# A change to a kernel

A Trainium2 kernel in Tile. Each change is traced through the code before it is run; then its result is given, and at the end why.

## The inputs

The reference program's inputs, by name, type and shape:

~~~text
x: float32 [8, 2048, 256]
adj: int32 [2048, 2048]
L0_gnn_Wq: float32 [256, 256]
L0_gnn_bq: float32 [256]
L0_gnn_Wk: float32 [256, 256]
L0_gnn_bk: float32 [256]
L0_gnn_Wv: float32 [256, 256]
L0_gnn_bv: float32 [256]
L0_gnn_Wo: float32 [256, 256]
L0_gnn_bo: float32 [256]
L0_gnn_gamma: float32 [256]
L0_gnn_beta: float32 [256]
L1_gnn_W: float32 [256, 256]
L1_gnn_a: float32 [128]
~~~

## The kernel

This version passes the check below.

~~~python
from contextlib import ExitStack
import concourse.bass as bass
import concourse.tile as tile
from concourse import mybir
from concourse.masks import make_identity
from concourse._compat import with_exitstack
F32 = mybir.dt.float32
BF16 = mybir.dt.bfloat16
I32 = mybir.dt.int32
FP8 = mybir.dt.float8e5
AF = mybir.ActivationFunctionType
ALU = mybir.AluOpType
PSUM = bass.MemoryType.PSUM
P = 128
EPS = 1e-5
GONE = -float(2**53)
NEG_MAX = -3.0e38
EDGE = 80.0
FULL = 57344.0
def bcast(ap, axis, n):
    ap = ap.unsqueeze(axis)
    shape = list(ap.shape)
    shape[axis] = n
    return ap.broadcast_to(shape)
def mean_rstd(nc, small, mv, n, tag):
    rstd = small.tile([P, n], F32, tag=tag, name=tag)
    nc.vector.tensor_scalar(rstd, mv[:, :, 1], EPS, None, ALU.add)
    nc.scalar.activation(rstd, rstd, AF.Sqrt)
    nc.vector.reciprocal(rstd, rstd)
    return rstd
def row_stats(nc, small, mv, row):
    st = small.tile([P, 6], F32, tag="st", name="st")
    nc.vector.bn_stats(st, row)
    nc.vector.bn_aggr(mv, st)
@with_exitstack
def layers(
    ctx, tc, x, adj, Wq, bq, Wk, bk, Wv, bv, Wo, bo, gamma, beta, W, a, x1, out, ident, dram, verdict
):
    nc = tc.nc
    B, N, F = x.shape
    H = 4
    DH = F // H
    QB = 512
    HALF = 2 * QB
    NQB = N // QB
    NKT = N // P
    NCH = N // 256
    NT = QB // P
    FC = F // P
    const = ctx.enter_context(tc.tile_pool(name="const_l", bufs=1))
    big = ctx.enter_context(tc.tile_pool(name="big", bufs=2))
    small = ctx.enter_context(tc.tile_pool(name="small", bufs=2))
    psum = ctx.enter_context(tc.tile_pool(name="psum", bufs=1, space=PSUM))
    ctx.enter_context(tc.manual_schedule())
    rest, used = [], [0]
    def pair(dtype=F32):
        n = QB if dtype == F32 else 2 * QB
        return psum.tile([P, 2, n], dtype, tag="big", name="big", bufs=3)
    def aux(dtype=F32):
        used[0] += 1
        return rest[0][:, 1, :] if rest else pair(dtype)[:, 0, :]
    def heads_tile(name, tag, bufs=2):
        return big.tile([P, 2, QB], F32, tag=tag, name=name, bufs=bufs)
    def load(rows, blk):
        xb = big.tile([P, NT, F], F32, tag="x", name="x", bufs=3)
        nc.sync.dma_start(xb, rows[blk * QB : (blk + 1) * QB, :].rearrange("(t p) f -> p t f", p=P))
        return xb
    def ahead(rows):
        coming = load(rows, 0)
        for blk in range(NQB):
            xb = coming
            if blk + 1 < NQB:
                coming = load(rows, blk + 1)
            yield xb
    power = const.tile([P, 1], F32, tag="power", name="power")
    nc.vector.memset(power, -0.5)
    def norms():
        rstd = small.tile([P, NKT], F32, tag="rstd", name="rstd", bufs=3)
        off = small.tile([P, NKT], F32, tag="off", name="off", bufs=3)
        return rstd, off
    def roots(mv, rstd, off, of):
        nc.gpsimd.tensor_scalar(rstd[:, of], mv[:, of, 1], EPS, None, ALU.add)
        nc.gpsimd.tensor_tensor(rstd[:, of], rstd[:, of], power.broadcast_to([P, of.stop - of.start]), ALU.pow)
        nc.gpsimd.tensor_scalar(off[:, of], mv[:, of, 0], -1.0, None, ALU.mult)
        nc.gpsimd.tensor_tensor(off[:, of], off[:, of], rstd[:, of], ALU.mult)
    def normal(xb, blk, two, norm):
        rstd, off = norm
        hs = []
        for t in (2 * two, 2 * two + 1):
            n = blk * NT + t
            h = big.tile([P, F], F32, tag="h", name="h", bufs=3)
            nc.scalar.activation(
                h, xb[:, t, :], AF.Relu, scale=rstd[:, n : n + 1], bias=off[:, n : n + 1]
            )
            hs.append(h)
        return hs
    def narrow(to, lhsT, rhs, start, stop):
        for j in range(0, P, 32):
            nc.tensor.matmul(to[j : j + 32], lhsT[:, j : j + 32], rhs, start=start, stop=stop)
    def flip(to, tile):
        nc.tensor.transpose(to, tile, ident)
    def turn(hs, two, hT):
        ps = aux().rearrange("p (t c r) -> p c t r", t=2, c=FC)
        for u in range(2):
            for c in range(FC):
                flip(ps[:, c, u, :], hs[u][:, c * P : (c + 1) * P])
        nc.scalar.copy(
            hT[:, :, two * 256 : (two + 1) * 256].rearrange("p c (t r) -> p c t r", t=2), ps
        )
    def block_turned(xb, blk, norm, hT):
        hs = normal(xb, blk, 0, norm)
        yield True
        turn(hs, 0, hT)
        hs = normal(xb, blk, 1, norm)
        yield
        turn(hs, 1, hT)
        yield
    def sides(rhs, two, hT):
        ps = aux().rearrange("p (t f) -> p t f", t=2)
        for u in range(2):
            t = 2 * two + u
            for ic in range(FC):
                narrow(
                    ps[:, u, :],
                    hT[:, ic, t * P : (t + 1) * P],
                    rhs[:, ic, :],
                    start=(ic == 0),
                    stop=(ic == FC - 1),
                )
        return ps
    aside = []
    here = [0]
    def advance():
        moved = False
        for steps_of in list(aside):
            got = next(steps_of, aside)
            if got is aside:
                aside.remove(steps_of)
            moved = moved or got is not False
            if got is None:
                break
        return moved
    def drain(until=lambda: False):
        while not until() and advance():
            pass
    limit = const.tile([P, NQB, NKT, QB], FP8, tag="limit", name="limit")
    below = const.tile([P, NQB, 2 * NT], I32, tag="below", name="below")
    made = []
    identb = const.tile([P, P], BF16, tag="identb", name="identb")
    nc.vector.tensor_copy(identb, ident)
    ones = const.tile([P, 32], F32, tag="ones", name="ones")
    nc.vector.memset(ones, 1.0)
    adj_in = [big.tile([P, 1024], I32, tag="kv", name="adj_in", bufs=12) for _ in range(3)]
    masks = big.tile([P, 2, 1024], BF16, tag="kv", name="masks", bufs=12)
    def make_limit(qb):
        parts = [(t, half) for t in range(NT) for half in range(2)]
        def fetch(k):
            t, half = parts[k]
            q0 = qb * QB + t * P
            raw = adj_in[(qb * len(parts) + k) % 3]
            nc.sync.dma_start(raw, adj[q0 : q0 + P, half * 1024 : (half + 1) * 1024])
            return raw
        def cast(k):
            m = masks[:, k % 2, :]
            nc.scalar.copy(m, raws[k])
            nc.vector.tensor_reduce(
                below[:, qb, k : k + 1], raws[k], mybir.AxisListType.X, ALU.min
            )
            return m
        raws = [fetch(k) for k in range(3)]
        yield True
        m = cast(0)
        yield True
        for k, (t, half) in enumerate(parts):
            if k + 3 < len(parts):
                raws.append(fetch(k + 3))
            ps = aux(BF16).rearrange("p (k q) -> p k q", q=P)
            for j in range(8):
                nc.tensor.transpose(ps[:, j, :], m[:, j * P : (j + 1) * P], identb)
            nc.vector.tensor_scalar(
                limit[:, qb, half * 8 : (half + 1) * 8, t * P : (t + 1) * P],
                ps, 0.0, 0.5, ALU.not_equal, ALU.subtract, saturate=False,
            )
            if k + 1 < len(parts):
                m = cast(k + 1)
            else:
                made.append(qb)
            yield
    def other_limits():
        for qb in range(1, NQB):
            yield from make_limit(qb)
    qkv, norm_of = {}, {}
    def block(b, blk, xb, following, qs, ks, vs):
        first = b and (b - 1) * NQB * NCH
        def due(*slots):
            return b == 0 or here[0] >= first + slots[blk]
        while b == 1 and len(made) < NQB:
            yield False
        while not due(0, NCH - 2, 2 * NCH - 2, 3 * NCH + 1):
            yield False
        hT = big.tile([P, FC, QB], F32, tag="hT", name="hT", bufs=1)
        yield from block_turned(xb, blk, norm_of[b], hT)
        following()
        for name in ("qkv" if blk == 2 else "kvq"):
            while not due(*{
                "k": (0, 0, 3 * NCH - 1, 3 * NCH + 1),
                "v": (0, 0, 3 * NCH + 1, 3 * NCH + 3),
                "q": (NCH - 2, 2 * NCH - 2, 3 * NCH - 2, 4 * NCH - 2),
            }[name]):
                yield False
            if name == "v":
                r = big.tile([P, NT, F], F32, tag="kv", name="v", bufs=12)
                for two in range(NT // 2):
                    nc.scalar.copy(r[:, 2 * two : 2 * two + 2, :], sides(wT["v"], two, hT))
                    if two == 1:
                        vs.append(r)
                    yield
                continue
            if name == "q":
                r = big.tile([P, FC, QB], F32, tag="q", name="qT", bufs=4)
            else:
                r = big.tile([P, FC, QB], F32, tag="kv", name="kT", bufs=12)
            for oc in range(FC):
                ps = aux()
                for ic in range(FC):
                    narrow(
                        ps,
                        wT[name][:, ic, oc * P : (oc + 1) * P],
                        hT[:, ic, :],
                        start=(ic == 0),
                        stop=(ic == FC - 1),
                    )
                nc.scalar.activation(
                    r[:, oc, :], ps, AF.Identity, bias=bcol[name][:, oc : oc + 1], scale=PART[name]
                )
                if oc == FC - 1:
                    (qs if name == "q" else ks).append(r)
                yield
    def batch(b):
        qkv[b] = ([], [], [])
        rstd, off = norm_of[b] = norms()
        mv = small.tile([P, NKT, 2], F32, tag="mv", name="mv", bufs=1)
        coming, counted, loaded = [], set(), []
        def statistics(blk, xb):
            for t in range(NT):
                row_stats(nc, small, mv[:, blk * NT + t, :], xb[:, t, :])
                if b and t % 2:
                    yield True
            roots(mv, rstd, off, slice(blk * NT, (blk + 1) * NT))
            if b:
                yield True
            counted.add(blk)
        def following():
            blk = len(loaded)
            if blk < NQB:
                xb = load(x[b], blk)
                loaded.append(blk)
                coming.append(xb)
                aside.append(statistics(blk, xb))
        following()
        if b == 0:
            following()
        yield True
        for blk in range(NQB):
            while blk not in counted:
                yield False
            yield from block(b, blk, coming.pop(0), following, *qkv[b])
    first_batch, first_limit = batch(0), make_limit(0)
    next(first_batch)
    PART = {"q": 0.5 / EDGE, "k": 1.0}
    wT = {}
    for name, w in (("q", Wq), ("k", Wk), ("v", Wv), ("o", Wo)):
        raw = big.tile([P, FC, F], F32, tag="c", name="w_raw")
        nc.sync.dma_start(raw, w.rearrange("(c p) f -> p c f", p=P))
        if name == "k":
            next(first_limit)
        if name == "o":
            got = big.tile([P, FC, F], F32, tag="c", name="w_halves")
            for oc in range(FC):
                nc.vector.tensor_copy(
                    got[:, oc, :].rearrange("p (s h d) -> p h s d", s=2, h=H),
                    raw[:, oc, :].rearrange("p (h s d) -> p h s d", s=2, h=H),
                )
            raw = got
        wT[name] = const.tile([P, FC, F], F32, tag=f"w{name}", name=f"w{name}")
        for ic in range(FC):
            ps = aux()[:, :F]
            for oc in range(FC):
                nc.tensor.transpose(
                    ps[:, oc * P : (oc + 1) * P], raw[:, oc, ic * P : (ic + 1) * P], ident
                )
            nc.scalar.copy(wT[name][:, ic, :], ps)
    bcol = {}
    for name, v in (("q", bq), ("k", bk)):
        bcol[name] = const.tile([P, FC], F32, tag=f"b{name}", name=f"b{name}")
        nc.sync.dma_start(bcol[name], v.rearrange("(c p) -> p c", p=P))
    nc.scalar.mul(bcol["q"], bcol["q"], PART["q"])
    brow = {}
    for name, v in (("o", bo), ("gamma", gamma), ("beta", beta)):
        brow[name] = const.tile([P, F], F32, tag=f"r{name}", name=f"r{name}")
        nc.sync.dma_start(brow[name], v.partition_broadcast(P))
    bv_col = small.tile([P, 2], F32, tag="bv", name="bv", bufs=1)
    for s in range(2):
        for h in range(H):
            f0 = h * DH + 32 * s
            nc.sync.dma_start(bv_col[32 * h : 32 * h + 32, s : s + 1], bv[f0 : f0 + 32].unsqueeze(1))
    spread_bv = big.tile([P, 2, P], F32, tag="h", name="spread_bv", bufs=3)
    nc.vector.tensor_copy(spread_bv, bcast(bv_col, 2, P))
    def bias():
        ps = aux()[:, :F]
        for s in range(2):
            nc.tensor.matmul(
                ps, spread_bv[:, s, :], wT["o"][:, s, :], start=(s == 0), stop=(s == 1)
            )
        nc.vector.scalar_tensor_tensor(brow["o"], ps, float(NCH), brow["o"], ALU.mult, ALU.add)
        yield
    def scores(qb, kt, hp, qs, ks):
        ps = pair()
        for hh in range(2):
            own = slice(hh * DH, (hh + 1) * DH)
            nc.tensor.matmul(
                ps[:, hh, :],
                ks[kt // NT][own, hp, (kt % NT) * P : (kt % NT + 1) * P],
                qs[qb][own, hp, :],
                start=True,
                stop=True,
            )
        e = heads_tile("E", "E", 10)
        nc.vector.scalar_tensor_tensor(
            e, ps, -0.5, bcast(limit[:, qb, kt, :], 1, 2), ALU.max, ALU.min
        )
        return e
    def exponential(e):
        nc.scalar.activation(e, e, AF.Exp, scale=0.25 * EDGE)
    def weigh(kt, part, es, vs, both, first):
        for h in range(H):
            mine = slice(h * DH + 32 * part, h * DH + 32 * part + 32)
            nc.tensor.matmul(
                both[32 * h : 32 * h + 32, part, :],
                vs[kt // NT][:, kt % NT, mine],
                es[h // 2][:, h % 2, :],
                start=first,
                stop=not first,
            )
    def add_up(es, sums):
        for h in range(H):
            nc.tensor.matmul(
                sums[32 * h : 32 * h + 32, :], ones, es[h // 2][:, h % 2, :], start=True, stop=True
            )
    def divide(sums):
        s = big.tile([P, QB], F32, tag="s", name="s", bufs=1)
        nc.scalar.copy(s, sums)
        got = small.tile([P, 16], F32, tag="sum", name="sum")
        nc.sync.dma_start(got, s[0:P:32, :].rearrange("h (j i) -> h j i", i=16))
        return got
    def spread(got):
        nc.vector.reciprocal(got, got)
        held = dram.tile([H, QB], F32, tag="inv", name="inv", bufs=3)
        nc.sync.dma_start(held.rearrange("h (j i) -> (h j) i", i=16), got)
        r = big.tile([P, QB], F32, tag="r", name="r", bufs=1)
        for h in range(H):
            nc.sync.dma_start(r[32 * h : 32 * h + 32, :], held[h, :].partition_broadcast(32))
        return r
    def accumulate(acc, both, r, first):
        to = acc if first else heads_tile("c", "c")
        for part in range(2):
            nc.vector.tensor_tensor(to[:, part, :], both[:, part, :], r, ALU.mult)
        if not first:
            nc.gpsimd.tensor_tensor(acc, acc, to, ALU.add)
    def finish(b, qb, acc):
        rstd, off = norm_of[b]
        xb = load(x[b], qb)
        n = here[0]
        while here[0] < n + 1:
            yield False
        yield True
        o = big.tile([P, NT, F], F32, tag="o", name="o")
        for t in range(NT):
            i = qb * NT + t
            nc.scalar.activation(
                o[:, t, :], xb[:, t, :], AF.Relu, scale=rstd[:, i : i + 1], bias=off[:, i : i + 1]
            )
        nc.gpsimd.tensor_tensor(o, o, bcast(brow["o"], 1, NT), ALU.add)
        yield True
        while here[0] < n + 2:
            yield False
        mv = small.tile([P, NT, 2], F32, tag="mv2", name="mv2")
        for two in range(NT // 2):
            ps = aux().rearrange("p (t f) -> p t f", t=2)
            for u in range(2):
                t = 2 * two + u
                for part in range(2):
                    narrow(
                        ps[:, u, :],
                        acc[:, part, t * P : (t + 1) * P],
                        wT["o"][:, part, :],
                        start=(part == 0),
                        stop=(part == 1),
                    )
            mine = o[:, 2 * two : 2 * two + 2, :]
            nc.vector.tensor_tensor(mine, mine, ps, ALU.add)
            yield
            for u in range(2):
                t = 2 * two + u
                row_stats(nc, small, mv[:, t, :], o[:, t, :])
        rstd2 = small.tile([P, NT], F32, tag="rstd2", name="rstd2")
        off2 = small.tile([P, NT], F32, tag="off2", name="off2")
        roots(mv, rstd2, off2, slice(0, NT))
        yield True
        n = here[0]
        while here[0] < n + 1:
            yield False
        for t in range(NT):
            nc.scalar.activation(
                o[:, t, :], o[:, t, :], AF.Identity,
                scale=rstd2[:, t : t + 1], bias=off2[:, t : t + 1],
            )
            if t == 1:
                yield True
        for k, more in enumerate((bcast(brow["gamma"], 1, NT), bcast(brow["beta"], 1, NT), xb)):
            yield True
            n = here[0]
            while here[0] < n + 1:
                yield False
            nc.gpsimd.tensor_tensor(o, o, more, ALU.add if k else ALU.mult)
        nc.gpsimd.dma_start(
            x1[b][qb * QB : (qb + 1) * QB, :].rearrange("(t p) f -> p t f", p=P), o
        )
        yield True
        n = here[0]
        while here[0] < n + 1:
            yield False
        for t in range(NT):
            row_stats(nc, small, moments[:, b, qb * NT + t, :], o[:, t, :])
        yield True
    shared = {}
    moments = const.tile([P, B, NKT, 2], F32, tag="moments", name="moments")
    least = const.tile([P, B, H], F32, tag="least", name="least")
    spans = const.tile([P, B, 2 * H], F32, tag="spans", name="spans")
    def sources_of(W, a):
        w = const.tile([P, FC, F], F32, tag="wq", name="w")
        nc.sync.dma_start(w, W.rearrange("(c p) f -> p c f", p=P))
        a_sb = big.tile([P, 4, DH], F32, tag="h", name="a", bufs=3)[:, :2, :]
        nc.sync.dma_start(a_sb, a.rearrange("(s d) -> s d", s=2).partition_broadcast(P))
        yield True
        wa = const.tile([P, FC, 32], F32, tag="wa", name="wa")
        nc.gpsimd.memset(wa, 0.0)
        for ic in range(FC):
            for s in range(2):
                prod = big.tile([P, H, DH], F32, tag="h", name="prod", bufs=3)
                nc.gpsimd.tensor_tensor(
                    prod, w[:, ic, :].rearrange("p (h d) -> p h d", h=H), bcast(a_sb[:, s, :], 1, H), ALU.mult
                )
                yield True
                nc.vector.tensor_reduce(
                    wa[:, ic, H * s : H * s + H], prod, mybir.AxisListType.X, ALU.add
                )
        shared["w"], shared["wa"] = w, wa
    def preparation(b):
        w, wa = shared["w"], shared["wa"]
        rstd, off = norms()
        roots(moments[:, b], rstd, off, slice(0, NKT))
        norm = rstd, off
        yield True
        er = const.tile([P, NQB, P], F32, tag="wv", name="er")
        hTs = []
        for blk, xb in enumerate(ahead(x1[b])):
            if blk == 0:
                yield True
            hT = big.tile([P, FC, QB], F32, tag="kv", name="hT1", bufs=12)
            yield from block_turned(xb, blk, norm, hT)
            ps = aux()[:, :P]
            for ic in range(FC):
                for c in range(NT):
                    nc.tensor.matmul(
                        ps[32 * c : 32 * c + 32, :],
                        wa[:, ic, :],
                        hT[:, ic, c * P : (c + 1) * P],
                        start=(ic == 0),
                        stop=(ic == FC - 1),
                    )
            nc.scalar.copy(er[:, blk, :], ps)
            hTs.append(hT)
            yield
        ends = small.tile([P, 2], F32, tag="ends", name="ends")
        nc.vector.tensor_reduce(ends[:, 0:1], er, mybir.AxisListType.XY, ALU.max)
        nc.vector.tensor_reduce(ends[:, 1:2], er, mybir.AxisListType.XY, ALU.min)
        held = dram.tile([2 * H, NQB, NT, P], F32, tag=f"er{b}", name=f"er{b}")
        for c in range(NT):
            nc.sync.dma_start(held[:, :, c, :], er[32 * c : 32 * c + 2 * H, :, :])
        bounds = dram.tile([P, 2], F32, tag=f"ends{b}", name=f"ends{b}")
        nc.sync.dma_start(bounds, ends)
        gm = big.tile([P, P, 2], F32, tag="h", name="gm", bufs=3)
        nc.sync.dma_start(
            gm.rearrange("p k s -> p (k s)"), bounds.rearrange("k s -> (k s)").partition_broadcast(P)
        )
        for _ in range(3):
            yield True
        top = small.tile([P, 2 * H], F32, tag="top", name="top")
        low = small.tile([P, 2 * H], F32, tag="bottom", name="bottom")
        each = gm.rearrange("p (c k) s -> p s k c", k=32)
        nc.vector.tensor_reduce(top, each[:, 0, : 2 * H, :], mybir.AxisListType.X, ALU.max)
        nc.vector.tensor_reduce(low, each[:, 1, : 2 * H, :], mybir.AxisListType.X, ALU.min)
        off_s = small.tile([P, H], F32, tag="off_s", name="off_s")
        nc.scalar.activation(off_s, top[:, :H], AF.Copy, scale=-0.8)
        off_d = small.tile([P, H], F32, tag="off_d", name="off_d")
        nc.scalar.activation(off_d, top[:, H:], AF.Copy, scale=-1.0)
        nc.gpsimd.tensor_tensor(spans[:, b, :], top, low, ALU.subtract)
        nc.gpsimd.tensor_tensor(least[:, b, :], top[:, :H], low[:, H:], ALU.add)
        yield True
        ps = aux().rearrange("p (b k) -> p b k", k=P)
        for blk in range(NQB):
            flip(ps[:, blk, :], er[:, blk, :])
        ed = ps.rearrange("p b (c k) -> p (b c) k", k=32)[:, :, H : 2 * H]
        far = small.tile([P, NKT, H], F32, tag="far", name="far")
        nc.vector.scalar_tensor_tensor(far, ed, -0.8, bcast(off_s, 1, NKT), ALU.mult, ALU.add)
        logs = small.tile([P, NKT // 2, 2, H], F32, tag="logs", name="logs", bufs=1)
        nc.vector.tensor_tensor(
            logs.rearrange("p n s h -> p (n s) h"), ed, bcast(off_d, 1, NKT), ALU.add
        )
        yield
        quot = small.tile([P, NKT // 2, H], F32, tag="quot", name="quot")
        nc.gpsimd.tensor_tensor(quot, logs[:, :, 0, :], logs[:, :, 1, :], ALU.subtract)
        nc.scalar.activation(far, far, AF.Exp)
        share = small.tile([P, NKT // 2, 2, H], F32, tag="share", name="share")
        nc.scalar.activation(share, logs, AF.Exp)
        yield True
        nc.scalar.activation(quot, quot, AF.Exp)
        for_sums = big.tile([P, NKT // 2, H, 32], F32, tag="o", name="for_sums")
        nc.scalar.copy(for_sums, bcast(share[:, :, 1, :], 3, 32))
        yield True
        while b == 0 and here[0] < (B - 1) * NQB * NCH + 3 * NCH + 4:
            yield False
        qn = []
        flat = share.rearrange("p n s h -> p (n s) h")
        for blk in range(NQB):
            q = big.tile([P, NT, F], F32, tag="kv", name="qn", bufs=12)
            for two in range(2):
                ps = sides(w, two, hTs[blk])
                n = blk * NT + 2 * two
                nc.vector.tensor_tensor(
                    q[:, 2 * two : 2 * two + 2, :].rearrange("p t (h d) -> p (t h) d", h=H),
                    ps.rearrange("p t (h d) -> p (t h) d", h=H),
                    bcast(flat[:, n : n + 2, :].rearrange("p t h -> p (t h)"), 2, DH),
                    ALU.mult,
                )
                if two == 1:
                    qn.append(q)
                if blk == NQB - 1 and two == 1:
                    shared[b] = qn, held, off_s, far, quot, for_sums
                yield
    def fill(qb):
        while here[0] < (B - 1) * NQB * NCH + qb * NCH + NCH - 1:
            yield False
        for two in range(NKT // 2):
            mine = limit[:, qb, 2 * two : 2 * two + 2, :]
            nc.scalar.activation(mine, mine, AF.Relu, scale=2.0 * FULL, saturate=False)
            yield True
    def last_batch():
        yield from batch(B - 1)
        yield from sources_of(W, a)
        yield from preparation(0)
    steps = [(b, qb, c) for b in range(B) for qb in range(NQB) for c in range(NCH)]
    aside += [first_batch, first_limit]
    for _ in range(6):
        advance()
    aside.append(bias())
    accs = {}
    def prepared(step):
        b, qb, c = step
        drain(lambda: qb in made and b in qkv and len(qkv[b][1]) > c // 2 and len(qkv[b][0]) > qb)
        qs, ks, _ = qkv[b]
        tiles = [[scores(qb, 2 * c + k, hp, qs, ks) for hp in range(2)] for k in range(2)]
        for e in tiles[0]:
            exponential(e)
        yield tiles
        for e in tiles[1]:
            exponential(e)
        added = []
        for hp in range(2):
            both = heads_tile("add", "add")
            nc.gpsimd.tensor_tensor(both, tiles[0][hp], tiles[1][hp], ALU.add)
            added.append(both)
        yield added
    weights = {}
    for n in range(-2, len(steps)):
        here[0] = n
        if n >= 0:
            b, qb, c = steps[n]
            if n == 0:
                aside.append(other_limits())
            if (qb, c) == (0, 1) and b + 1 < B:
                aside.append(batch(b + 1) if b + 2 < B else last_batch())
            if b == B - 1 and c == NCH - 2:
                aside.append(fill(qb))
            drain(lambda: len(qkv[b][2]) > c // 2)
            both = psum.tile([P, 2, QB], F32, tag="both", name="both")
            def contexts(k):
                for part in range(2):
                    weigh(2 * c + k, part, weights[n][0][k], qkv[b][2], both, k == 0)
            contexts(0)
        coming = prepared(steps[n + 2]) if n + 2 < len(steps) else iter(())
        weights[n + 2] = [next(coming, None)]
        inside = -1 <= n < len(steps) - 1
        if inside:
            sums = pair()[:, 0, :]
            add_up(weights[n + 1][1], sums)
            got = divide(sums)
        weights[n + 2].append(next(coming, None))
        if n >= 0:
            contexts(1)
            if c == 0:
                accs[qb] = heads_tile("acc", "acc")
            accumulate(accs[qb], both, r, c == 0)
            weights.pop(n)
            if c == NCH - 1:
                aside.insert(0, finish(b, qb, accs[qb]))
        if inside:
            r = spread(got)
        used[0] = 0
        late = n < 0 or qb == NQB - 1 or (qb == NQB - 2 and c > NCH - 3) or (qb == 0 and c < 4)
        for _ in range(3):
            if used[0] < (3 if n < NQB * NCH // 2 else 2 if n < NQB * NCH or late else 1):
                advance()
    inverse_most = const.tile([P, 4 * B], F32, tag="most", name="most")
    def sources(held, hp, half):
        es = []
        for hh in range(2):
            e = big.tile([P, HALF], F32, tag="add", name="es")
            nc.sync.dma_start(
                e,
                held[2 * hp + hh, 2 * half : 2 * half + 2, :, :]
                .rearrange("b c p -> (b c p)")
                .partition_broadcast(P),
            )
            es.append(e)
        return es
    def nears(es, hp, off_s):
        got = []
        for hh in range(2):
            h = 2 * hp + hh
            near = places[hh]
            nc.scalar.activation(
                near.rearrange("p b q -> p (b q)"), es[hh], AF.Exp, scale=0.8, bias=off_s[:, h : h + 1]
            )
            got.append(near)
        return got
    def clipped(jt, hp, half, near, far):
        got = []
        for hh in range(2):
            h = 2 * hp + hh
            e = heads_tile("e", "E", 10)
            nc.vector.scalar_tensor_tensor(
                e, near[hh], far[:, jt, h : h + 1], limit[:, 2 * half : 2 * half + 2, jt, :],
                ALU.max, ALU.min,
            )
            got.append(e)
        return got
    def weigh_rows(jt, hp, es, qn, acc):
        for blk in range(2):
            for q in range(4):
                nc.tensor.matmul(
                    acc[32 * q : 32 * q + 32, blk, :],
                    qn[jt // NT][:, jt % NT, hp * P + 32 * q : hp * P + 32 * q + 32],
                    es[q // 2][:, blk, :],
                    start=(jt == 0),
                    stop=(jt == NKT - 1),
                )
    def add_up_rows(m, hp, parts, for_sums, den):
        for k, ts in enumerate(parts):
            for q in range(4):
                nc.tensor.matmul(
                    den[32 * q : 32 * q + 32, :],
                    for_sums[:, m, 2 * hp + q // 2, :],
                    ts[q // 2][:, q % 2, :],
                    start=(m == 0 and k == 0),
                    stop=(m == NKT // 2 - 1 and k + 1 == len(parts)),
                )
    def mine(to, blk, hp):
        return to[blk * QB : (blk + 1) * QB, hp * P : (hp + 1) * P].rearrange("(t p) f -> p t f", p=P)
    def ending(k, cT, dT):
        b, hp, half = passes[k]
        xs = big.tile([P, 2, NT, P], F32, tag="acc", name="xh")
        for blk in range(2):
            nc.sync.dma_start(xs[:, blk, :, :], mine(x1[b], 2 * half + blk, hp))
        yield True
        ps = aux().rearrange("p (c k) -> p c k", c=NT)
        for c in range(NT):
            flip(ps[:, c, :], dT[:, c * P : (c + 1) * P])
        r = small.tile([P, 2, NT, 2], F32, tag="inverse", name="inverse")
        nc.vector.reciprocal(r, ps.rearrange("p c (h b k) -> p b c h k", h=2, b=2)[:, :, :, :, 0])
        nc.vector.tensor_reduce(
            inverse_most[:, k : k + 1], r.rearrange("p b c h -> p (b c h)"), mybir.AxisListType.X, ALU.max
        )
        yield
        for blk in range(2):
            ps = aux().rearrange("p (t f) -> p t f", t=NT)
            for t in range(NT):
                flip(ps[:, t, :], cT[:, blk, t * P : (t + 1) * P])
            both = big.tile([P, 2, NT, P], F32, tag="c", name="z")
            z, low = both[:, 0, :, :], both[:, 1, :, :]
            nc.vector.tensor_tensor(
                z.rearrange("p t (h d) -> p (t h) d", h=2),
                ps.rearrange("p t (h d) -> p (t h) d", h=2),
                bcast(r[:, blk, :, :].rearrange("p c h -> p (c h)"), 2, DH),
                ALU.mult,
            )
            yield
            xh = xs[:, blk, :, :]
            nc.scalar.activation(low, z, AF.Relu, scale=-1.0)
            nc.scalar.activation(low, low, AF.Exp, scale=-1.0)
            nc.scalar.activation(z, z, AF.Relu)
            nc.scalar.activation(xh, xh, AF.Copy, bias=-1.0)
            yield True
            nc.gpsimd.tensor_tensor(z, z, low, ALU.add)
            nc.gpsimd.tensor_tensor(xh, xh, z, ALU.add)
            yield True
            nc.sync.dma_start(mine(out[b], 2 * half + blk, hp), xh)
    LAG = 2
    places = [pair() for _ in range(3)]
    rest.append(places[2])
    passes = [(b, hp, half) for b in range(B) for hp in range(2) for half in range(2)]
    rounds = [(k, jt) for k in range(len(passes)) for jt in range(NKT)]
    drain(lambda: 0 in shared)
    following, near = {0: sources(shared[0][1], 0, 0)}, []
    def begun(k, jt):
        b, hp, half = passes[k]
        if jt == 0:
            near[:] = nears(following.pop(k), hp, shared[b][2])
        return clipped(jt, hp, half, near, shared[b][3])
    ready = [begun(*rounds[0]), begun(*rounds[1])]
    due, ts, acc, den = [], None, None, None
    for s, (k, jt) in enumerate(rounds):
        here[0] = len(steps) + s // 4
        b, hp, half = passes[k]
        qn, held, off_s, far, quot, for_sums = shared[b]
        if s + 2 < len(rounds):
            ready.append(begun(*rounds[s + 2]))
        now = ready.pop(0)
        if jt == 0:
            acc = psum.tile([P, 2, QB], F32, tag="both", name="acc1")
            if hp == half == 0 and b + 1 < B:
                aside.append(preparation(b + 1))
        if jt == (2 if k % 4 < 3 else 8) and k + 1 < len(passes):
            b1, hp1, half1 = passes[k + 1]
            drain(lambda: b1 in shared)
            following[k + 1] = sources(shared[b1][1], hp1, half1)
        weigh_rows(jt, hp, now, qn, acc)
        if jt % 2 == 0:
            ts = []
            for hh in range(2):
                t = heads_tile("t", "q", 4)
                h = 2 * hp + hh
                nc.scalar.activation(t, now[hh], AF.Copy, scale=quot[:, jt // 2, h : h + 1])
                ts.append(t)
        elif jt + 1 < NKT:
            for hh in range(2):
                nc.gpsimd.tensor_tensor(ts[hh], ts[hh], now[hh], ALU.add)
            due.append((s + LAG, jt // 2, [ts]))
        else:
            cT = big.tile([P, 2, QB], F32, tag="hT", name="cT", bufs=1)
            for blk in range(2):
                nc.scalar.copy(cT[:, blk, :], acc[:, blk, :])
            due.append((s, jt // 2, [ts, now]))
        while due and due[0][0] <= s:
            _, m, parts = due.pop(0)
            if m == 0:
                den = rest[0][:, 0, :]
            add_up_rows(m, hp, parts, for_sums, den)
        if jt == NKT - 1:
            dT = const.tile([P, QB], F32, tag="wk", name="dT")
            nc.scalar.copy(dT, den)
            aside.insert(0, ending(k, cT, dT))
        if jt != NKT - 3:
            advance()
    drain()
    bad = small.tile([P, 4], F32, tag="bad", name="bad", bufs=1)
    worst = small.tile([P, 4], F32, tag="worst", name="worst", bufs=1)
    nc.vector.tensor_reduce(worst[:, 0:1], spans, mybir.AxisListType.XY, ALU.max)
    nc.vector.tensor_reduce(worst[:, 1:2], least, mybir.AxisListType.XY, ALU.min)
    nc.vector.tensor_reduce(worst[:, 2:3], inverse_most, mybir.AxisListType.X, ALU.max)
    lowest = small.tile([P, 1], I32, tag="lowest", name="lowest", bufs=1)
    nc.vector.tensor_reduce(lowest, below, mybir.AxisListType.XY, ALU.min)
    nc.vector.tensor_copy(worst[:, 3:4], lowest)
    for k, (bound, op) in enumerate(
        ((60.0, ALU.is_gt), (-12.0, ALU.is_lt), (1e26, ALU.is_gt), (0.0, ALU.is_lt))
    ):
        nc.vector.tensor_scalar(bad[:, k : k + 1], worst[:, k : k + 1], bound, None, op)
    ps = aux()
    nc.tensor.matmul(ps[:1, :4], ones[:, 0:1], bad, start=True, stop=True)
    total = small.tile([1, 1], F32, tag="total", name="total", bufs=1)
    nc.vector.tensor_reduce(total, ps[:1, :4], mybir.AxisListType.X, ALU.add)
    nc.vector.tensor_scalar(verdict, total, 0.0, None, ALU.is_gt)
@with_exitstack
def gat_layer(ctx, tc, x1, adj, W, a, out, ident):
    nc = tc.nc
    B, N, F = out.shape
    H = 4
    D = F // H
    BLK = 512
    NB = N // BLK
    NT = BLK // P
    NI = N // P
    FC = F // P
    const = ctx.enter_context(tc.tile_pool(name="a_const", bufs=1))
    rows = ctx.enter_context(tc.tile_pool(name="a_rows", bufs=5))
    wide = ctx.enter_context(tc.tile_pool(name="a_wide", bufs=3))
    work = ctx.enter_context(tc.tile_pool(name="a_work", bufs=2))
    small = ctx.enter_context(tc.tile_pool(name="a_small", bufs=4))
    ps_big = ctx.enter_context(tc.tile_pool(name="a_ps_big", bufs=2, space=PSUM))
    ps_pj = ctx.enter_context(tc.tile_pool(name="a_ps_pj", bufs=1, space=PSUM))
    ps_o = ctx.enter_context(tc.tile_pool(name="a_ps_o", bufs=2, space=PSUM))
    def load_x(b, blk):
        xb = rows.tile([P, NT, F], F32, tag="x", name="x")
        nc.sync.dma_start(
            xb, x1[b][blk * BLK : (blk + 1) * BLK, :].rearrange("(t p) f -> p t f", p=P)
        )
        return xb
    first = [load_x(0, blk) for blk in range(NB)]
    w_sb = const.tile([P, FC, F], F32, tag="w", name="w")
    nc.sync.dma_start(w_sb, W.rearrange("(c p) f -> p c f", p=P))
    a_src = const.tile([P, 2], F32, tag="a_src", name="a_src")
    nc.vector.memset(a_src, 0.0)
    a_col = const.tile([P, 1], F32, tag="a_col", name="a_col")
    for hh in range(2):
        own = slice(hh * D, (hh + 1) * D)
        nc.sync.dma_start(a_src[own, hh : hh + 1], a[:D].unsqueeze(1))
        nc.sync.dma_start(a_col[own, :], a[D:].unsqueeze(1))
    a_dst = const.tile([P, P], F32, tag="a_dst", name="a_dst")
    nc.vector.tensor_copy(a_dst, a_col.broadcast_to([P, P]))
    mask = []
    for i in range(NI):
        raw = wide.tile([P, N], I32, tag="wide", name="adj_in")
        nc.sync.dma_start(raw, adj[i * P : (i + 1) * P, :])
        m = const.tile([P, N], BF16, tag=f"mask{i}", name=f"mask{i}")
        nc.vector.tensor_scalar(m, raw, 0.0, GONE, ALU.is_le, ALU.mult)
        mask.append(m)
    def pj():
        return ps_pj.tile([P, 1024], F32, tag="pj", name="pj")
    def project(xb):
        mv = small.tile([P, NT, 2], F32, tag="mv", name="mv", bufs=2)
        for t in range(NT):
            row_stats(nc, small, mv[:, t, :], xb[:, t, :])
        rstd = mean_rstd(nc, small, mv, NT, "rstd")
        ps = pj().rearrange("p (c f) -> p c f", c=2)
        for t in range(NT):
            h = work.tile([P, F], F32, tag="h", name="h")
            nc.vector.tensor_scalar(h, xb[:, t, :], mv[:, t, 0:1], 0.0, ALU.subtract, ALU.max)
            nc.scalar.activation(h, h, AF.Copy, scale=rstd[:, t : t + 1])
            for c in range(FC):
                nc.tensor.transpose(
                    ps[:, c, t * P : (t + 1) * P], h[:, c * P : (c + 1) * P], ident
                )
        hT = work.tile([P, FC, BLK], F32, tag="hT", name="hT", bufs=1)
        nc.scalar.copy(hT, ps)
        ps = pj().rearrange("p (t f) -> p t f", t=NT)
        for t in range(NT):
            for ic in range(FC):
                nc.tensor.matmul(
                    ps[:, t, :],
                    hT[:, ic, t * P : (t + 1) * P],
                    w_sb[:, ic, :],
                    start=(ic == 0),
                    stop=(ic == FC - 1),
                )
        qn = rows.tile([P, NT, F], F32, tag="qn", name="qn", bufs=7)
        nc.vector.tensor_copy(qn, ps)
        ps = pj().rearrange("p (c f) -> p c f", c=2)
        for oc in range(FC):
            for ic in range(FC):
                nc.tensor.matmul(
                    ps[:, oc, :],
                    w_sb[:, ic, oc * P : (oc + 1) * P],
                    hT[:, ic, :],
                    start=(ic == 0),
                    stop=(ic == FC - 1),
                )
        qT = rows.tile([P, FC, BLK], F32, tag="qT", name="qT", bufs=4)
        nc.scalar.copy(qT, ps)
        ps = pj()[:, : NT * H].rearrange("p (t h) -> p t h", h=H)
        for t in range(NT):
            for oc in range(FC):
                nc.tensor.matmul(
                    ps[:, t, 2 * oc : 2 * oc + 2],
                    qT[:, oc, t * P : (t + 1) * P],
                    a_src,
                    start=True,
                    stop=True,
                )
        es = small.tile([P, NT, H], F32, tag="es", name="es", bufs=8)
        nc.vector.tensor_scalar(es, ps, 0.8, None, ALU.mult)
        return xb, qn, qT, es
    def destinations(h, blocks):
        own = slice((h % 2) * D, (h % 2 + 1) * D)
        ed = work.tile([P, N], F32, tag="ed", name="ed")
        ed02 = work.tile([P, N], F32, tag="ed02", name="ed02")
        for two in range(NB // 2):
            ps = pj()
            for k in range(2):
                nc.tensor.matmul(
                    ps[:, k * BLK : (k + 1) * BLK],
                    a_dst[own, :],
                    blocks[2 * two + k][2][own, h // 2, :],
                    start=True,
                    stop=True,
                )
            cols = slice(two * 1024, (two + 1) * 1024)
            nc.vector.tensor_copy(ed[:, cols], ps)
            nc.scalar.activation(ed02[:, cols], ps, AF.Copy, scale=0.2)
        return ed, ed02
    def attend(h, i, ed, ed02, blocks):
        es = blocks[i // NT][3]
        e = wide.tile([P, N], F32, tag="wide", name="e")
        nc.vector.scalar_tensor_tensor(
            e, ed, es[:, i % NT, h : h + 1], ed02, ALU.add, ALU.max
        )
        top = small.tile([P, 1], F32, tag="top", name="top")
        nc.vector.tensor_tensor_reduce(
            e, e, mask[i], 1.0, NEG_MAX, ALU.add, ALU.max, top
        )
        nc.vector.tensor_scalar(top, top, -1.0, None, ALU.mult)
        return e, top
    def exponentials(e, top):
        den = small.tile([P, 1], F32, tag="den", name="den")
        nc.scalar.activation(e, e, AF.Exp, bias=top, accum_out=den)
        return den
    def turn(e):
        eT = []
        for half in range(2):
            ps = ps_big.tile([P, 8, P], F32, tag="eT", name="eT_ps")
            for k in range(8):
                j = half * 8 + k
                nc.tensor.transpose(ps[:, k, :], e[:, j * P : (j + 1) * P], ident)
            t = wide.tile([P, 8, P], F32, tag="eT", name="eT")
            nc.scalar.copy(t, ps)
            eT.append(t)
        return eT
    def weigh(h, eT, blocks):
        ps = ps_o.tile([P, D], F32, tag="o", name="o_ps")
        for j in range(NI):
            nc.tensor.matmul(
                ps,
                eT[j // 8][:, j % 8, :],
                blocks[j // NT][1][:, j % NT, h * D : (h + 1) * D],
                start=(j == 0),
                stop=(j == NI - 1),
            )
        return ps
    def finish(b, h, i, ps, den, blocks):
        r = small.tile([P, 1], F32, tag="r", name="r")
        nc.vector.reciprocal(r, den)
        lo = small.tile([P, D], F32, tag="lo", name="lo", bufs=2)
        hi = small.tile([P, D], F32, tag="hi", name="hi", bufs=2)
        nc.vector.tensor_scalar(lo, ps, r, 0.0, ALU.mult, ALU.min)
        nc.vector.tensor_scalar(hi, ps, r, 0.0, ALU.mult, ALU.max)
        nc.scalar.activation(lo, lo, AF.Exp)
        nc.gpsimd.tensor_scalar(lo, lo, -1.0, None, ALU.add)
        nc.gpsimd.tensor_tensor(hi, hi, lo, ALU.add)
        xb = blocks[i // NT][0]
        mine = xb[:, i % NT, h * D : (h + 1) * D]
        nc.gpsimd.tensor_tensor(mine, mine, hi, ALU.add)
        if h == H - 1 and i % NT == NT - 1:
            blk = i // NT
            nc.gpsimd.dma_start(
                out[b, blk * BLK : (blk + 1) * BLK, :].rearrange("(t p) f -> p t f", p=P), xb
            )
    blocks = [project(xb) for xb in first]
    steps = [(h, i) for h in range(H) for i in range(NI)]
    last = len(steps) - 1
    for b in range(B):
        eds = {0: destinations(0, blocks)}
        e, top = attend(*steps[0], *eds[0], blocks)
        den = exponentials(e, top)
        weighed = None
        following = []
        for n, (h, i) in enumerate(steps):
            if n < last:
                h1, i1 = steps[n + 1]
                e1, top1 = attend(h1, i1, *eds[h1], blocks)
            eT = turn(e)
            if n < last:
                den1 = exponentials(e1, top1)
            if n:
                finish(b, *steps[n - 1], *weighed, blocks)
            weighed = weigh(h, eT, blocks), den
            if i == NI // 2 and h + 1 < H:
                eds[h + 1] = destinations(h + 1, blocks)
            if h == H - 1 and i in (5, 9, 13) and b + 1 < B:
                following.append(project(load_x(b + 1, len(following))))
            e, den = e1, den1
        finish(b, *steps[last], *weighed, blocks)
        if b + 1 < B:
            following.append(project(load_x(b + 1, len(following))))
        blocks = following
@with_exitstack
def adj_preln_kernel(
    ctx: ExitStack,
    tc: tile.TileContext,
    x, adj, Wq, bq, Wk, bk, Wv, bv, Wo, bo, gamma, beta, W, a, out,
):
    nc = tc.nc
    B, N, F = x.shape
    const = ctx.enter_context(tc.tile_pool(name="const", bufs=1))
    dram = ctx.enter_context(tc.tile_pool(name="dram", bufs=1, space=bass.MemoryType.DRAM))
    ident = const.tile([P, P], F32, tag="ident", name="ident")
    make_identity(nc, ident)
    x1 = [dram.tile([N, F], F32, tag=f"x1_{b}", name=f"x1_{b}") for b in range(B)]
    verdict = const.tile([1, 1], I32, tag="verdict", name="verdict")
    layers(
        tc, x, adj, Wq, bq, Wk, bk, Wv, bv, Wo, bo, gamma, beta, W, a, x1, out, ident, dram, verdict
    )
    with tc.If(nc.values_load(verdict, min_val=0, max_val=1) != 0):
        gat_layer(tc, x1, adj, W, a, out, ident)
_INS = [
    "x", "adj", "L0_gnn_Wq", "L0_gnn_bq", "L0_gnn_Wk", "L0_gnn_bk", "L0_gnn_Wv", "L0_gnn_bv",
    "L0_gnn_Wo", "L0_gnn_bo", "L0_gnn_gamma", "L0_gnn_beta", "L1_gnn_W", "L1_gnn_a",
]
_OUTS = [((8, 2048, 256), "float32")]
def kernel(**inputs):
    import numpy as _np
    import concourse.bacc as _bacc
    import concourse.tile as _tile
    from concourse import mybir as _mybir
    from concourse.bass_utils import run_bass_kernel_spmd as _run
    nc = _bacc.Bacc("TRN2", target_bir_lowering=False, num_devices=1)
    arrays, args = {}, []
    for name in _INS:
        v = _np.ascontiguousarray(inputs[name])
        arrays[f"in_{name}_dram"] = v
        args.append(
            nc.dram_tensor(
                f"in_{name}_dram", v.shape, _mybir.dt.from_np(v.dtype), kind="ExternalInput"
            ).ap()
        )
    for i, (shape, dtype) in enumerate(_OUTS):
        dt = _mybir.dt.from_np(_np.dtype(dtype))
        args.append(nc.dram_tensor(f"out_{i}_dram", shape, dt, kind="ExternalOutput").ap())
    with _tile.TileContext(nc) as tc:
        adj_preln_kernel(tc, *args)
    r = _run(nc, [arrays], core_ids=[0])
    got = tuple(r.results[0][f"out_{i}_dram"] for i in range(len(_OUTS)))
    return got[0]
~~~

## The check

Each version is built for the chip and then run in the instruction-level simulator with its race detector on. The run must end, and the outputs must be finite and agree with the reference within bounds. A version can fail by a data race, a semaphore race, a deadlock, NaN or inf, wrong values, a read of memory that it has not written, or a refusal by the build. The simulator fills memory that was never written with NaN and refuses most reads of bytes that still belong to an earlier tile. Tile gives a tile its slot at its first write; tiles of one tag take their slots in the order in which the code first writes them, while other ready work may be reordered; a deadlock over slots is found when the kernel is built. The race detector takes semaphore waits and drains, with what follows from them, as order. Queue order serves between TensorE's matmuls and transposes, except in the row-tile case below; on another engine it does not order a compute instruction's write after an earlier compute instruction's read, whatever the distance. It also counts as data races, when nothing orders them, two engines on one PSUM bank and 32-partition quadrant, reads included; two matmuls from different row tiles of one tiling mode into one bank and quadrant; and two Pool instructions in which different Q7 cores both read or both write the same 16 partitions, the cores being counted from each operand's start partition. A wait on an engine's compute instruction covers its earlier compute instructions. Most reads of SBUF or PSUM bytes last written under another tensor's name are refused, padding included.

## Change 1, to the kernel above

~~~diff
--- before.py
+++ after.py
@@ -190,17 +190,19 @@
         for qb in range(1, NQB):
             yield from make_limit(qb)
     qkv, norm_of = {}, {}
-    def block(b, blk, xb, following, qs, ks, vs):
-        first = b and (b - 1) * NQB * NCH
+    TURN = (1, NCH - 2, 2 * NCH - 2, 3 * NCH + 1)
+    def first_of(b):
+        return (b - 1) * NQB * NCH
+    def block(b, blk, xb, turned, qs, ks, vs):
         def due(*slots):
-            return b == 0 or here[0] >= first + slots[blk]
-        while b == 1 and len(made) < NQB:
-            yield False
-        while not due(0, NCH - 2, 2 * NCH - 2, 3 * NCH + 1):
+            return b == 0 or here[0] >= first_of(b) + slots[blk]
+        while not due(*TURN):
             yield False
         hT = big.tile([P, FC, QB], F32, tag="hT", name="hT", bufs=1)
         yield from block_turned(xb, blk, norm_of[b], hT)
-        following()
+        turned.append(blk)
+        while b == 1 and len(made) < NQB:
+            yield False
         for name in ("qkv" if blk == 2 else "kvq"):
             while not due(*{
                 "k": (0, 0, 3 * NCH - 1, 3 * NCH + 1),
@@ -240,33 +242,38 @@
         qkv[b] = ([], [], [])
         rstd, off = norm_of[b] = norms()
         mv = small.tile([P, NKT, 2], F32, tag="mv", name="mv", bufs=1)
-        coming, counted, loaded = [], set(), []
-        def statistics(blk, xb):
-            for t in range(NT):
-                row_stats(nc, small, mv[:, blk * NT + t, :], xb[:, t, :])
-                if b and t % 2:
-                    yield True
-            roots(mv, rstd, off, slice(blk * NT, (blk + 1) * NT))
-            if b:
+        ready, turned = [], []
+        def slot():
+            n = here[0]
+            while b and here[0] < n + 1:
+                yield False
+        def statistics():
+            for blk in range(NQB):
+                while (
+                    here[0] < first_of(b) + TURN[blk] - 2 or len(turned) < blk
+                    if b
+                    else blk > len(turned) + 1
+                ):
+                    yield False
+                xb = load(x[b], blk)
                 yield True
-            counted.add(blk)
-        def following():
-            blk = len(loaded)
-            if blk < NQB:
-                xb = load(x[b], blk)
-                loaded.append(blk)
-                coming.append(xb)
-                aside.append(statistics(blk, xb))
-        following()
-        if b == 0:
-            following()
-        yield True
+                yield from slot()
+                for t in range(NT):
+                    row_stats(nc, small, mv[:, blk * NT + t, :], xb[:, t, :])
+                    if b and t % 2:
+                        yield True
+                roots(mv, rstd, off, slice(blk * NT, (blk + 1) * NT))
+                yield from slot()
+                ready.append(xb)
+        aside.insert(0, statistics())
         for blk in range(NQB):
-            while blk not in counted:
+            while len(ready) <= blk:
                 yield False
-            yield from block(b, blk, coming.pop(0), following, *qkv[b])
+            yield from block(b, blk, ready[blk], turned, *qkv[b])
     first_batch, first_limit = batch(0), make_limit(0)
     next(first_batch)
+    for _ in range(2):
+        next(aside[0])
     PART = {"q": 0.5 / EDGE, "k": 1.0}
     wT = {}
     for name, w in (("q", Wq), ("k", Wk), ("v", Wv), ("o", Wo)):
@@ -399,10 +406,9 @@
                     )
             mine = o[:, 2 * two : 2 * two + 2, :]
             nc.vector.tensor_tensor(mine, mine, ps, ALU.add)
-            yield
-            for u in range(2):
-                t = 2 * two + u
-                row_stats(nc, small, mv[:, t, :], o[:, t, :])
+        yield
+        for t in range(NT):
+            row_stats(nc, small, mv[:, t, :], o[:, t, :])
         rstd2 = small.tile([P, NT], F32, tag="rstd2", name="rstd2")
         off2 = small.tile([P, NT], F32, tag="off2", name="off2")
         roots(mv, rstd2, off2, slice(0, NT))
@@ -417,11 +423,14 @@
             )
             if t == 1:
                 yield True
-        for k, more in enumerate((bcast(brow["gamma"], 1, NT), bcast(brow["beta"], 1, NT), xb)):
+        for k in range(3):
+            if k == 1:
+                xb = load(x[b], qb)
             yield True
             n = here[0]
             while here[0] < n + 1:
                 yield False
+            more = (bcast(brow["gamma"], 1, NT), bcast(brow["beta"], 1, NT), xb)[k]
             nc.gpsimd.tensor_tensor(o, o, more, ALU.add if k else ALU.mult)
         nc.gpsimd.dma_start(
             x1[b][qb * QB : (qb + 1) * QB, :].rearrange("(t p) f -> p t f", p=P), o
@@ -599,6 +608,8 @@
                 for part in range(2):
                     weigh(2 * c + k, part, weights[n][0][k], qkv[b][2], both, k == 0)
             contexts(0)
+        used[0] = 0
+        advance()
         coming = prepared(steps[n + 2]) if n + 2 < len(steps) else iter(())
         weights[n + 2] = [next(coming, None)]
         inside = -1 <= n < len(steps) - 1
@@ -617,11 +628,8 @@
                 aside.insert(0, finish(b, qb, accs[qb]))
         if inside:
             r = spread(got)
-        used[0] = 0
-        late = n < 0 or qb == NQB - 1 or (qb == NQB - 2 and c > NCH - 3) or (qb == 0 and c < 4)
-        for _ in range(3):
-            if used[0] < (3 if n < NQB * NCH // 2 else 2 if n < NQB * NCH or late else 1):
-                advance()
+        if n < NQB * NCH or used[0] == 0 or qb == NQB - 1 or qb == 0 and c < NCH // 2:
+            advance()
     inverse_most = const.tile([P, 4 * B], F32, tag="most", name="most")
     def sources(held, hp, half):
         es = []
~~~

### Trace

1. The hunks in order.
 - `block`: `TURN` (first slot 1), `first_of`; the wait on `made` moves behind the write of `hT` (tag "hT", one slot).
 - `batch`: one `statistics` generator at the front of `aside`; it loads tag "x" (three slots) and writes `mv` (one slot), `rstd`, `off`.
 - Setup: two extra `next(aside[0])`.
 - `finish`: both `aux` pairs precede all `row_stats`.
 - `finish`: a second `load(x[b], qb)` at k == 1.
 - Main loop: one `advance()` before `prepared`, one conditional at the end.

2. Does `hT` collide between batches 0 and 1 now that the `made` wait is later? With NQB=4, NCH=8, `aside` is [S0, B0, L0] for six advances, then bias. S0 counts blk 1, then holds at `blk > len(turned) + 1` until blk 0 is turned. At n=-2 the drain needs limit 0. Each block of B0 lets L0 move only at its True yield, so B0 runs its four blocks before L0 makes its eight None steps. Batch 1 is appended only at n=1, so all readers of batch 0's `hT` precede its write. It closes, and the same order closes `mv`.

3. Batch 1 by hand. `other_limits` yields True twice at n=0, then None at n=1..4, so batch 1 first runs about n=5, and limit 1 is made by n=4, before n=6 needs it. S1 loads blk 0 at 5. The limits end near 15; block 0 has turned half by 11 and waits holding `hT`, which no limit touches. Projections k, v, q run about 16–19, blk 1 about 20–24, blk 2 about 26–30, blk 3 about 31–35. `prepared` at n=30 needs one kT; at n=36 it needs four, and blk 3's kT is written about 33. No drain stops short.

4. Slots of "kv", 12: does the advance placed before `prepared` take a slot too early? Live are k0–k3 and v0–v3 of the running batch and k0, v0, k1, v1 of the next, exactly 12. The blk 2 kT is allowed from relative step 23, while k0 is last read by `prepared` of relative step 25, run at 23 after that first advance. A kT written in that first advance would wait on a reader behind it. So the actual trip matters. For a middle batch: finish's matmuls break the advance at relative 1; S loads blk 0 at 4, ready at 8, turn 8–10, k 11–12, v 13–14, q 15–16. Blk 1 turns at 17–19, k 20–21, v 22–23, q 24. Blk 2 turns 25–26, with q before k, so kT comes at 28. Batch 1 is no earlier (step 3). The permission is early but the place in the list is not; k0 is free by then.

5. The q slots, 4: blk 0's q is allowed from 6 and arrives about 15, after `prepared` read qs[0] last at 5. Blk 3's is allowed from 30; qs[3] is last read by `prepared` at 29. Closed.

6. Slots of "x", 3. For b > 0 `len(turned) < blk` keeps one statistics tile live. A finish has either its first or its second tile live, never both, because the first ends with the Relu. Neighbouring finishes can overlap: the one of relative 7 starts at 7, has its Relu at 8, loads its second tile at 15 and adds it at 19. The one of 15 loads at 16 and reads at 17. S's blk 1 tile is read out at 17, and S loads blk 2 only at 21. That is three. At 24 the second tile of finish 15 joins the first of finish 23 and blk 2's tile, again three; S loads blk 3 at 27.

7. The tightest stretch: `preparation(0)` has two "x" tiles through `ahead`. The last batch ends about n=228; sources run 228–230; preparation loads 0 and 1 at 231, just after finish(6,3) adds its second tile: two. At 232 tile 0 is read out. In the closing advance of 231 finish(7,0) loads: tiles 0 and 1, its own, three. The old second is added in the first advance of 231. At 236 tile 2 loads: 1 and 2, two. Finish's is read at 233 and tile 3 loads at 239. It never reaches four.

8. "o", two slots: finish 7 writes at 10 and ends with moments at 23; finish 15 writes at 18; finish 23 writes in the second advance of 25, the first three counts being rough. Finish -1 ends about 10. Two suffice. The one slot each of "s" and "r" is touched by no generator. `norms` has three: the old batch's last Relu is at relative 0–2, and with the running and next batch this is at most three.

9. Finish without its inner yield: each `ps` is read by `tensor_tensor` before the next `aux`, and the tags there keep three PSUM pairs. `row_stats` reads `o` afterwards on VectorE, and Tile tracks that dependency. Then `roots` reads full `mv`. The late `more` picks up the reloaded `xb`, the same rows of x as before, so the residual is the same. No new operand kind appears; Pool gets SBUF only, as the PSUM page of the Trainium skill requires.

10. The first advance lies between `contexts(0)` and `contexts(1)`, whose group in "both" stays open. The advance's matmuls go to tag "big", another tile and other banks, and the Trainium skill's PSUM page confines a start flag's clearing to its own bank. The sum is not disturbed.

11. Could a drain stop on `slot()`'s False? It can only when a needed block is still counting. At relative 4 of the next batch blk 3 is already projected, and at 30 only blk 0 is needed. Closed.

12. Weighing: no certain fault is found. The riskiest new access is the "x" load of finish(7,0) beside preparation's tiles, closed by the Relu reads and by `load` coming only at `k == 1`. Next is kT of blk 2 against k0, closed by actual progress only. The forecast is a pass, with a slot deadlock as the remaining doubt.

Verdict before the run: it passes the check (chance of passing: 77 in 100).

### Result

The version deadlocked.

~~~text
DeadlockException: Deadlock detected!
Tile for_sums_23746 (needed by I-23747, InstTensorCopy from kernel.py::539) is waiting for a slot of tag 'o' of pool 'big' (bufs=2); all of that tag's slots are held by o_22922, o_23609.
Tile big_23852 (needed by I-23853, InstMatmult from kernel.py::328) is waiting for a slot of tag 'big' (without tag= or offset=, a tile's tag is its name) of pool 'psum' (bufs=3); all of that tag's slots are held by big_23782, big_23842, big_23847.
If the tiles on a line above must be live at the same time, raise bufs= for their tag or give some of them another tag.
  line 1046, in kernel: with _tile.TileContext(nc) as tc:
~~~

## Trying a fix

The message's `for_sums_23746` is preparation(0)'s tile of tag "o"; the holders `o_22922` and `o_23609` belong to two finishes. Recounted, batch 7 ends at 228. Then `used[0] == 0` withholds the closing `advance()` in most steps that ran a matmul. So finish(7,1) writes `o` at 241 and reaches its `moments` only at 251, finish(7,2) writes `o` at 248, and `for_sums` comes in the second advance of 249. Its ScalarE copy blocks work behind it; the PSUM pairs likely back up for that reason. Step 8 left out `for_sums`, which stays live into the rounds. While it lives, finishes must use one slot in turn. "kv" is full and SBUF nearly so; two advances in every step of the last batch supply that.

~~~diff
--- before.py
+++ after.py
@@ -629,5 +629,5 @@
         if inside:
             r = spread(got)
-        if n < NQB * NCH or used[0] == 0 or qb == NQB - 1 or qb == 0 and c < NCH // 2:
+        if n < NQB * NCH or used[0] == 0 or b == B - 1 or qb == NQB - 1 or qb == 0 and c < NCH // 2:
             advance()
     inverse_most = const.tile([P, 4 * B], F32, tag="most", name="most")
~~~

With two advances a step, a finish inserted at n writes `o` in the second advance of n+1 and reads its moments in the first of n+9, just before the next finish writes. `for_sums` lands about 243 beside one `o`. Preparation's "x" tiles reach three, never four, and "kv" stays at 12. In the rounds finish(7,3) ends about round 24, before the next `for_sums` about 30. The one-advance margin and later, unrun code remain the risk. Chance of passing: 80 in 100.

The patched version passed the check.

The run confirms the repair of the slot deadlock as a whole; it was not run on a chip. It does not confirm the recounted step numbers. The patch cures the fault by placing each finish's last use before the next finish's first write, so that `for_sums` finds a free slot. It gives up the change's thinner pacing in the last batch's middle steps. The hold on "o" still rests on pacing: in the rounds, finish(7,3) must end before `preparation(1)` writes its `for_sums`.

## Why change 1 failed

The deciding rule: a slot passes on only after its holder's last use, and under this kernel's `tc.manual_schedule()` an instruction that waits for a slot holds up everything written after it on its engine. With `bufs=2`, a third tile's first write waits until the uses of one of the two holders have ended. A last reader that stands later in the code makes this a deadlock when it waits, even indirectly, for work held up behind that first write. The waiting ScalarE copy into `for_sums` holds up `divide`'s later `nc.scalar.copy(s, sums)`, for which `nc.vector.reciprocal(got, got)` waits. The message prints the held slots, not the path back to the finish's last reads.

Before the change, up to three advances a step, while `used[0]` allowed, likely let a finish end before `for_sums` needed its slot; that version passed, but the exact placement is not printed.

On a chip. The build stops while the instructions are being ordered, so no program exists and nothing reaches a chip.

The trace in hindsight. Step 8 failed: ""o", two slots: finish 7 writes at 10 and ends with moments at 23; finish 15 writes at 18". Its conclusion, "Two suffice", is the false part: it assumed that `finish` is the only user. The printed line `for_sums = big.tile([P, NKT // 2, H, 32], F32, tag="o", name="for_sums")` is a second one. The step's own figures fill both slots from 18 to 23, so setting that line beside them would have raised the question.

Step 7 followed `preparation(0)` only for tag "x" and stopped before its later tiles. Step 12 named a slot deadlock as the remaining doubt but ranked "x" and "kv", not "o". The patched version keeps both "o" lines and alters only when the generators advance.

To carry over. When a change alters how often interleaved generators advance, list every `tile()` of each shared tag, under whatever name, and compare first write to last read in code order at the pace of each stretch, including a tile that stays live long afterwards.
